# A change to a kernel

A Trainium2 kernel in raw Bass. Each change is traced through the code before it is run; then its result is given, and at the end why.

## The inputs

From the reference program:

~~~python
kernel_name = 'mk_macaron_d1_jaxref_r4_9a4957'
~~~

The reference program's inputs, by name, type and shape:

~~~text
L0_attn_x: float32 [4, 1024, 256]
L0_attn_ln_w: float32 [256]
L0_attn_ln_b: float32 [256]
L0_attn_W_in: float32 [256, 1120]
L0_attn_conv_w: float32 [4, 1, 544]
L0_attn_conv_b: float32 [544]
L0_attn_A_log: float32 [64]
L0_attn_Dp: float32 [64]
L0_attn_dt_bias: float32 [64]
L0_attn_rms_w: float32 [512]
L0_attn_W_out: float32 [512, 256]
L0_ffn_router_w: float32 [8, 256]
L0_ffn_w1: float32 [8, 256, 512]
L0_ffn_w2: float32 [8, 512, 256]
~~~

## The kernel

This version passes the check below. Parts that the changes do not touch are left out, as marked.

~~~python
import math
from contextlib import ExitStack
import concourse.bass as bass
from concourse import mybir
F32, F16 = mybir.dt.float32, mybir.dt.float16
U32, I32 = mybir.dt.uint32, mybir.dt.int32
ALU = mybir.AluOpType
ACT = mybir.ActivationFunctionType
AX = mybir.AxisListType
ds = bass.ds
P = 128
B, T, D = 4, 1024, 256
E, HID = 8, 512
QT = P // B
NT = B * T // P
KD, KH = D // P, HID // P
CAP = B * T + P
NS = 2 * NT + E
WSCALE = 64.0
EPS = 1e-5
DI, DS_, DC, NH = 512, 16, 4, 64
HP = DI // NH
# ... lines 23 to 32 stand in the diff
V_W = [KD, KD, (NB + 1) * DC, NB + 1, NB, NH, NH, NH]
V_OFF = [sum(V_W[:i]) for i in range(len(V_W) + 1)]
RUN = dict.fromkeys(("var", "rstd", "count_ps", "pad", "table", "slots"), 1)
RUN |= dict.fromkeys(("xh", "xh_free", "hi", "lo", "logit_ps", "dm", "ohb", "rank_ps", "scat_free", "ed", "xt_ps", "xt",
                      "slot", "drow_free", "yg_free", "gi"), NT)
RUN |= dict.fromkeys(("turned", "xin_free", "xth", "xth_free", "up", "h_free", "hr", "hq", "hh", "hh_free", "hl", "hl_free",
                      "down", "y_free", "ysb"), NS)
RUN |= {"ohacc": NT + 1, "padded": 16 * E, "scat": 32 * NT // NROW, "xin": 8 * NS, "yst": 8 * NS, "yg": 16 * NT, "xnew": 0}
TABLE_STEPS = 43
class Chain:
    def __init__(self, eng, sem, per_tile, before=0):
        self.eng, self.sem, self.per, self.before = eng, sem, per_tile, before
    def at(self, tile):
        self.base, self.n = tile * self.per + self.before * self.per, 0
    def link(self, ins):
        self.n += 1
        ins.then_inc(self.sem, 1)
        self.eng.wait_ge(self.sem, self.base + self.n)
    def done(self):
        assert self.n == self.per, (self.n, self.per)
def build(nc, a, out):
    with ExitStack() as ctx:
        def sb(name, shape, dt=F32):
            return ctx.enter_context(nc.sbuf_tensor(name, shape, dt))
        def sem(name):
            return ctx.enter_context(nc.semaphore(name))
        banks = [ctx.enter_context(nc.psum_tensor(f"bank{i}", [P, 512], F32)) for i in range(8)]
        X = sb("X", [P, NT * D])
        w1 = {h: sb(f"w1{h}", [P, E * KD * HID], F16) for h in "hl"}
        w2 = {h: sb(f"w2{h}", [P, E * KH * D], F16) for h in "hl"}
        rw = sb("rw", [P, KD * E])
        cst = sb("cst", [P, C_OFF[-1]])
        cst16 = sb("cst16", [P, 3 * P], F16)
        def const(i, n=None):
            return cst[:, C_OFF[i]:C_OFF[i] + (n or C_W[i])]
        ident = const(C_ID)
# ... lines 69 to 73 left out
        disp = nc.dram_tensor("disp", (E * CAP, 2 * D), F16, kind="Internal").ap()
        yrows = nc.dram_tensor("yrows", (NS * P, D), F32, kind="Internal").ap()
        arena = sb("arena", [P, ARENA])
        used = [0]
        def carve(cols, dt=F32, rows=P):
            n = cols * (1 if dt != F16 else 0) or cols // 2
            at, used[0] = used[0], used[0] + n
            assert used[0] <= ARENA, used[0]
            v = arena[0:rows, at:at + n]
            return v if dt == F32 else v.bitcast(dt)
        xh = [carve(D) for p in range(2)]
        drow = [carve(2 * D, F16) for p in range(NROW)]
        xT = [carve(D) for p in range(2)]
# ... lines 87 to 91 left out
        ohb = [sb(f"ohb{p}", [P, E], F16) for p in range(2)]
        ohacc = [sb(f"ohacc{p}", [P, E], F16) for p in range(2)]
        dm = [sb(f"dm{p}", [P, 1]) for p in range(2)]
        ed = [sb(f"ed{p}", [P, 1]) for p in range(2)]
        den = [sb(f"den{p}", [P, 2]) for p in range(2)]
        rk = [sb(f"rk{p}", [P, E]) for p in range(2)]
        junk = sb("junk", [P, 2 * E])
        slotf = [sb(f"slotf{p}", [P, 2]) for p in range(2)]
        sloti = [sb(f"sloti{p}", [P, 2], U32) for p in range(NROW)]
        slots = sb("slots", [P, 2 * NT], U32)
        slotd = sb("slotd", [P, 2 * NT])
        eidx = sb("eidx", [P, 2 * NT])
# ... lines 104 to 110 stand in the diff
        nti = sb("nti", [P, E], I32)
# ... lines 112 to 120 stand in the diff
        xTh = [carve(4 * P, F16) for p in range(2)]
        hr = [carve(HID) for p in range(2)]
        hq = [carve(HID) for p in range(2)]
# ... lines 124 to 129 stand in the diff
        yg = [[sb(f"yg{p}{j}", [P, D]) for j in range(2)] for p in range(2)]
        mv1 = [sb(f"mv1{p}", [P, 2]) for p in range(2)]
        st = [sb(f"st{p}", [P, 6]) for p in range(2)]
# ... lines 133 to 138 stand in the diff
        wdt = sb("wdt", [P, KD * NH])
        wo = sb("wo", [P, NB * D])
        vec = sb("vec", [P, V_OFF[-1]])
        negA = sb("negA", [P, NH])
        xm = sb("xm", [P, D])
        xn = sb("xn", [P, D])
        xnT = [sb(f"xnT{p}", [P, D]) for p in range(2)]
        U = [sb(f"U{p}", [P, (NB + 1) * B * (QT + DC - 1)]) for p in range(2)]
        cv = sb("cv", [P, (NB + 1) * P])
        th = sb("th", [P, (NB + 1) * P])
        bm = sb("bm", [B * DS_, P])
        cm = [sb(f"cm{p}", [B * DS_, P]) for p in range(2)]
        bt = [sb(f"bt{p}", [P, B * DS_]) for p in range(2)]
        cbr = sb("cbr", [P, QT])
        cb = [sb(f"cb{p}", [P, QT]) for p in range(2)]
        xs = [sb(f"xs{p}", [P, DI]) for p in range(2)]
        dtx = [sb(f"dtx{p}", [P, DI]) for p in range(2)]
# ... lines 156 to 161 stand in the diff
        dtxw = sb("dtxw", [P, DI])
        yi = [sb(f"yi{p}", [P, DI]) for p in range(2)]
        y1 = sb("y1", [P, DI])
        y2 = sb("y2", [P, DI])
        tz = sb("tz", [P, DI])
        gz = [sb(f"gz{p}", [P, DI]) for p in range(2)]
        G = sb("G", [P, DI])
        GT = carve(DI)
        xd = carve(DI)
# ... lines 171 to 174 left out
        def S(name):
            if name not in s:
                s[name] = sem(name)
            return s[name]
        def hold(eng, name):
            eng.sem_inc(S(f"held_{name}"), 1)
        def Xk(k):
            return X[:, ds(k * D, D)] if not isinstance(k, int) else X[:, k * D:(k + 1) * D]
        def row(t, k, n):
            return t[:, ds(k * n, n)]
        xv = a["x"].rearrange("b (k t) d -> k b t d", t=QT)
        ov = out.rearrange("b (k t) d -> k b t d", t=QT)
        NCHUNK = E * KD * HID // 2048
        def sync_load(sp):
            sp.dma_start(cst[:, :], a["consts"]).then_inc(S("const_in"), 16)
            sp.dma_start(cst16[:, :], a["consts16"]).then_inc(S("const_in"), 16)
            sp.dma_start(rw[:, :], a["router"].rearrange("(c p) e -> p c e", p=P)).then_inc(S("const_in"), 16)
            for b in range(B):
                sp.dma_start(X[b * QT:(b + 1) * QT, :].rearrange("t (k d) -> t k d", d=D),
                             a["x"][b].rearrange("(k t) d -> t k d", t=QT)).then_inc(S("x_in"), 16)
# ... lines 195 to 197 left out
            for v in views:
                for c in range(NCHUNK):
                    if n >= 2:
                        sp.wait_ge(S("stage_used"), n - 1)
                    for j in range(2):
                        sp.dma_start(stage[n % 2][:, j * 1024:(j + 1) * 1024].rearrange("p (c h) -> p c h", c=v[0].shape[1]),
                                     v[2 * c + j]).then_inc(S(f"stage_in{n % 2}"), 16)
                    n += 1
        def split_weights(dve, act):
            n = 0
            for w in (w1, w2):
                for c in range(NCHUNK):
                    hi, lo = (w[h][:, c * 2048:(c + 1) * 2048] for h in "hl")
                    if act:
                        act.wait_ge(S(f"stage_in{n % 2}"), 32 * (n // 2 + 1))
                        act.activation(hi, stage[n % 2][:, :], ACT.Copy, scale=WSCALE).then_inc(S("high_done"), 1)
                    else:
                        dve.wait_ge(S("high_done"), n + 1)
                        dve.scalar_tensor_tensor(out=lo, in0=stage[n % 2][:, :], scalar=WSCALE, in1=hi,
                                                 op0=ALU.mult, op1=ALU.subtract).then_inc(S("stage_used"), 1)
                    n += 1
        def stats(dve, r):
            ch = Chain(dve, S("stats_chain"), 3, r * NT)
            with dve.Fori(0, NT // 2) as i:
                for p in range(2):
                    k = i * 2 + p
                    ch.at(k)
                    ch.link(dve.bn_stats(st[p][:, :], Xk(k)))
                    hold(dve, "dve")
                    ch.link(dve.bn_aggr(mv1[p][:, :], st[p][:, :]))
                    ch.link(dve.tensor_copy(row(mv, k, 2), mv1[p][:, :]))
                    ch.done()
            v = mv[:, :].rearrange("p (k two) -> p k two", two=2)[:, :, 1]
            dve.tensor_scalar(var[:, :], v, EPS, None, ALU.add).then_inc(S("var"), 1)
# ... lines 232 to 240 stand in the diff
            dve.wait_ge(S("rstd"), 1 + r * RUN["rstd"])
            dve.memset(ohacc[0][:, :], 0.0).then_inc(S("ohacc"), 1)
            dve.wait_ge(S("const_in"), 48)
            if r == 0:
                dve.sem_inc(S("xh_free"), 2)
            def norm(k, p):
                dve.wait_ge(S("xh_free"), k + 1 + r * RUN["xh_free"])
                dve.tensor_scalar(xh[p][:, :], Xk(k), row(mv, k, 2)[:, 0:1], row(rstd, k, 1),
                                  ALU.subtract, ALU.mult).then_inc(S("xh"), 1)
            def low(k, q):
                p = q % 2
                dve.wait_ge(S("hi"), k + 1 + r * RUN["hi"])
                dve.tensor_tensor(drow[q][:, D:2 * D], xh[p][:, :], drow[q][:, 0:D], ALU.subtract)\
                    .then_inc(S("lo"), 1)
            def choose(k, q, more=True):
# ... lines 256 to 259 left out
                hold(dve, "dve")
                ch.link(dve.max(out=mx[p][:, :], in_=lg[p][:, :]))
                dve.tensor_tensor(dm[p][:, :], mx[p][:, 1:2], mx[p][:, 0:1], ALU.subtract).then_inc(S("dm"), 1)
                hold(dve, "dve")
                ch.link(dve.max_index(ix[p][:, :], mx[p][:, :], lg[p][:, :]))
                ch.link(dve.tensor_copy(ixf[p][:, :], ix[p][:, 0:2]))
                for j in range(2):
                    ch.link(dve.tensor_scalar(oh[p][:, j * E:(j + 1) * E], const(C_IOTA), ixf[p][:, j:j + 1], None,
# ... lines 268 to 276 left out
                ch.link(dve.tensor_tensor(rk[p][:, :], banks[4 + p][:, 0:E], const(C_ECAP), ALU.add))
# ... lines 278 to 302 left out
            c2 = Chain(dve, S("table_chain"), TABLE_STEPS, r)
            c2.at(0)
            c2.link(dve.tensor_copy(cnt[:, :], banks[4][:, 0:E]))
            c2.link(dve.tensor_tensor(pade[:, :], cnt[:, :], const(C_ECAP), ALU.add))
            c2.link(dve.tensor_scalar(pade[:, :], pade[:, :], const(C_TRI), None, ALU.add))
# ... lines 308 to 318 left out
            c2.link(dve.tensor_scalar(tcl[:, :], cst[0:1, C_OFF[C_TAB]:C_OFF[C_TAB] + NS], ntf[0:1, E:E + 1], None, ALU.min))
            pv = past[:, :].rearrange("o (t e) -> o t e", e=E)
            c2.link(dve.tensor_tensor(pv, tcl[:, :].unsqueeze(2).to_broadcast([1, NS, E]),
                                      cum[0:1, :].unsqueeze(1).to_broadcast([1, NS, E]), ALU.is_ge))
            c2.link(dve.tensor_reduce(tabf[:, 0:NS], pv, AX.X, ALU.add))
            c2.link(dve.tensor_tensor(pv, pv, skip[0:1, :].unsqueeze(1).to_broadcast([1, NS, E]), ALU.mult))
            c2.link(dve.tensor_reduce(tabf[:, NS:2 * NS], pv, AX.X, ALU.add))
            c2.link(dve.scalar_tensor_tensor(out=tabf[:, NS:2 * NS], in0=tcl[:, :], scalar=float(P),
                                             in1=tabf[:, NS:2 * NS], op0=ALU.mult, op1=ALU.add))
            c2.link(dve.tensor_copy(tabi[:, :], tabf[:, :]))
            dve.sem_inc(S("table"), 1)
            c2.link(dve.tensor_tensor(shift[:, :], cum[:, :], ntf[:, 0:E], ALU.subtract))
            c2.link(dve.scalar_tensor_tensor(out=shift[:, :], in0=shift[:, :], scalar=float(P), in1=const(C_ECAP),
                                             op0=ALU.mult, op1=ALU.subtract))
# ... lines 333 to 337 left out
        def route_act(act, r):
            if r == 0:
                act.sem_inc(S("drow_free"), NROW)
            def rows(k, q):
# ... lines 342 to 344 left out
                act.activation(drow[q][:, 0:D], xh[p][:, :], ACT.Copy).then_inc(S("hi"), 1)
                act.wait_ge(S("xt_ps"), k + 1 + r * RUN["xt_ps"])
                act.activation(xT[p][:, :], banks[p][:, 0:D], ACT.Copy).then_inc(S("xt"), 1)
# ... lines 348 to 351 left out
            def ratio(k, q):
                act.wait_ge(S("dm"), k + 1 + r * RUN["dm"])
                act.activation(ed[q % 2][:, :], dm[q % 2][:, :], ACT.Exp).then_inc(S("ed"), 1)
            def step(i, q):
                k = i * NROW + q
                rows(k + 1, (q + 1) % NROW)
                ratio(k, q)
                used(k + 1)
            rows(0, 0)
# ... lines 361 to 396 left out
        def route_pool(pool, r):
# ... lines 398 to 403 left out
            def send(i, q):
# ... lines 405 to 407 left out
                hold(pool, "pool")
# ... lines 409 to 412 left out
                    sent(i, q - 2)
                elif not isinstance(i, int):
                    sent(i - 1, q + 2)
            for q in range(NROW):
                send(0, q)
            with pool.Fori(1, NT // NROW) as i:
                for q in range(NROW):
                    send(i, q)
# ... lines 421 to 427 stand in the diff
        def experts_sync(sp, r):
            sp.wait_ge(S("padded"), 16 * E + r * RUN["padded"])
            sp.wait_ge(S("table"), 1 + r * RUN["table"])
            if r == 0:
                sp.sem_inc(S("xin_free"), 2)
            with sp.Fori(0, NS // 2) as i:
                for p in range(2):
                    t = i * 2 + p
                    at = sp.value_load(tabi[0:1, ds(t + NS, 1)], min_val=0, max_val=E * CAP - P)
                    sp.wait_ge(S("xin_free"), t + 1 + r * RUN["xin_free"])
                    sp.dma_start(xin[p][:, :], disp[ds(at, P), :]).then_inc(S(f"xin_{p}"), 16)
        def experts_store(pool, r):
            with pool.Fori(0, NS // 2) as i:
                for p in range(2):
                    t = i * 2 + p
                    pool.wait_ge(S("ysb"), t + 1 + r * RUN["ysb"])
                    pool.dma_start(yrows[ds(t * P, P), :], ysb[p][:, :]).then_inc(S(f"yst_{p}"), 16)
        def experts_pe(pe, r):
            pe.wait_ge(S("table"), 1 + r * RUN["table"])
            def turn(i, p, t):
                pe.wait_ge(S(f"xin_{p}"), i * 16 + 16 + r * RUN["xin"])
                pe.wait_ge(S("xth_free"), t + 1 + r * RUN["xth_free"])
                for c in range(4):
                    m = pe.transpose(banks[p].bitcast(F16)[:, c * P:(c + 1) * P], xin[p][:, c * P:(c + 1) * P], ident16)
# ... lines 452 to 465 left out
            def down(p, t, e):
                pe.wait_ge(S("hl"), t + 1 + r * RUN["hl"])
                pe.wait_ge(S("y_free"), t + 1 + r * RUN["y_free"])
                o = banks[4 + p][:, 0:D]
                for c in range(KH):
                    hi, lo = hh[p][:, c * P:(c + 1) * P], hl[p][:, c * P:(c + 1) * P]
                    for n, (x, w) in enumerate(((hi, "h"), (hi, "l"), (lo, "h"))):
                        mm = pe.matmul(o, x, w2[w][:, ds(e * (KH * D) + c * D, D)],
# ... lines 474 to 480 left out
            with pe.Fori(0, NS // 2 - 1) as i:
# ... lines 482 to 488 left out
            e0, e1 = expert(NS - 2), expert(NS - 1)
            up(1, NS - 1, e1)
            down(0, NS - 2, e0)
            down(1, NS - 1, e1)
        def experts_act(act, r):
            def relu(p, t):
                act.wait_ge(S("up"), t + 1 + r * RUN["up"])
                act.wait_ge(S("hl_free"), t + 1 + r * RUN["hl_free"])
                act.activation(hr[p][:, :], banks[2 + p][:, :], ACT.Relu, scale=1.0 / WSCALE).then_inc(S("hr"), 1)
# ... lines 498 to 501 left out
            def yout(p, t, i):
                act.wait_ge(S("down"), t + 1 + r * RUN["down"])
                act.sem_inc(S("hh_free"), 1)
                if not isinstance(i, int) or i:
                    act.wait_ge(S(f"yst_{p}"), i * 16 + r * RUN["yst"])
                act.activation(ysb[p][:, :], banks[4 + p][:, 0:D], ACT.Copy).then_inc(S("ysb"), 1)
# ... lines 508 to 520 left out
            with act.Fori(1, NS // 2 - 1) as i:
                pair(i)
            relu(1, NS - 1)
            yout(0, NS - 2, NS // 2 - 1)
            yout(1, NS - 1, NS // 2 - 1)
        def experts_dve(dve, r):
            def take(p, t):
                dve.wait_ge(S("turned"), t + 1 + r * RUN["turned"])
                dve.sem_inc(S("xin_free"), 1)
                dve.tensor_copy(xTh[p][:, :], banks[p].bitcast(F16)[:, 0:4 * P]).then_inc(S("xth"), 1)
            def low(p, t):
# ... lines 532 to 536 left out
                dve.tensor_tensor(hl[p][:, :], hq[p][:, :], hh[p][:, :], ALU.subtract).then_inc(S("hl"), 1)
# ... lines 538 to 542 left out
            with dve.Fori(0, NS // 2 - 1) as i:
# ... lines 544 to 547 left out
            low(1, NS - 1)
        def combine_pool(pool, r):
            for p in range(2):
                pool.wait_ge(S(f"yst_{p}"), 16 * (NS // 2) + r * RUN["yst"])
            pool.wait_ge(S("slots"), 1 + r * RUN["slots"])
            with pool.Fori(0, NT // 2) as i:
                for p in range(2):
                    k = i * 2 + p
                    pool.wait_ge(S("yg_free"), k + 1 + r * RUN["yg_free"])
                    hold(pool, "pool")
                    pool.tensor_copy(gi[p][:, :], row(slots, k, 2)).then_inc(S("gi"), 1)
                    pool.wait_ge(S("gi"), k + 1 + r * RUN["gi"])
                    hold(pool, "pool")
# ... lines 561 to 576 left out
        def heads(ap, n):
            return ap.unsqueeze(2).to_broadcast([ap.shape[0], NH, n])
        def by_head(ap):
            return ap.rearrange("p (h e) -> p h e", h=NH)
        def taps(p, lo, n):
            return U[p][:, :].rearrange("p (j b t) -> p j b t", b=B, t=QT + DC - 1)[:, :, :, lo:lo + n]
        def mamba_load(sp):
            for t, name in ((wz, "wz"), (wx, "wx"), (wbc, "wbc"), (wdt, "wdt"), (wo, "wo")):
# ... lines 585 to 590 stand in the diff
            turn(0, "ABC")
            turn(1, "ABCD")
            with eng.Fori(1, NT // 2 - 1) as n:
                turn(n * 2, "ABCD", 0)
                turn(n * 2 + 1, "ABCD", 1)
            turn(NT - 2, "BCD")
            turn(NT - 1, "CD")
            turn(NT, "D")
        def after(eng, name, count):
            if not isinstance(count, int) or count > 0:
                eng.wait_ge(S(name), count)
# ... lines 602 to 617 stand in the diff
            def combine(k, p):
                ca.at(k)
                dve.wait_ge(S(f"yg_{p}"), k * 16 + (32 - 16 * p))
                for j in range(2):
                    ca.link(dve.scalar_tensor_tensor(out=Xk(k), in0=yg[p][j][:, :], scalar=wts[:, ds(k * 2 + j, 1)],
                                                     in1=Xk(k), op0=ALU.mult, op1=ALU.add))
                dve.sem_inc(S("yg_free"), 1)
                ca.link(dve.bn_stats(ma[:, 0:6], Xk(k)))
                hold(dve, "dve")
                ca.link(dve.bn_aggr(ma[:, 6:8], ma[:, 0:6]))
                dve.tensor_scalar(ma[:, 8:9], ma[:, 7:8], EPS, None, ALU.add).then_inc(S("m_va"), 1)
            def norm(k, p):
                dve.wait_ge(S("m_ra"), k + 1)
                ca.link(dve.tensor_scalar(xm[:, :], Xk(k), ma[:, 6:7], ma[:, 9:10], ALU.subtract, ALU.mult))
                ca.link(dve.bn_stats(mb[:, 0:6], xm[:, :]))
                hold(dve, "dve")
                ca.link(dve.bn_aggr(mb[:, 6:8], mb[:, 0:6]))
                dve.tensor_scalar(mb[:, 8:9], mb[:, 7:8], EPS, None, ALU.add).then_inc(S("m_vb"), 1)
            def norm2(k, p):
# ... lines 637 to 639 left out
                dve.tensor_scalar(xn[:, :], xm[:, :], mb[:, 6:7], mb[:, 9:10], ALU.subtract, ALU.mult)\
                    .then_inc(S("m_xn"), 1)
            def dt_in(k, p):
                dve.wait_ge(S("m_dtp"), k + 1)
                dve.tensor_tensor(v, banks[0][:, 2 * P:2 * P + NH], vc(V_DTB), ALU.add).then_inc(S("m_v"), 1)
# ... lines 645 to 647 left out
            def dt_out(k, p):
                cb_.at(k)
                dve.wait_ge(S("m_e"), k + 1)
                cb_.link(dve.tensor_scalar(den_, e_, 2.0, None, ALU.add))
                cb_.link(dve.reciprocal(den_, den_))
                cb_.link(dve.tensor_tensor(s_, e_, den_, ALU.mult))
                cb_.link(dve.tensor_tensor(s2, s_, s_, ALU.mult))
                cb_.link(dve.tensor_scalar(q, s2, 1.0 / 15, None, ALU.mult))
                for c in (13, 11, 9, 7, 5, 3):
                    cb_.link(dve.scalar_tensor_tensor(out=q, in0=q, scalar=1.0 / c, in1=s2, op0=ALU.add, op1=ALU.mult))
                cb_.link(dve.scalar_tensor_tensor(out=l, in0=q, scalar=1.0, in1=s_, op0=ALU.add, op1=ALU.mult))
                cb_.link(dve.tensor_scalar(v, v, 0.0, None, ALU.max))
# ... lines 660 to 666 stand in the diff
                dve.wait_ge(S("m_U"), k + 1)
                dve.wait_ge(S("m_hist"), k + 1)
                for c in range(DC):
                    for j in range(NB + 1):
                        o = cv[:, j * P:(j + 1) * P].rearrange("p (b t) -> p b t", t=QT)
                        u = taps(p, c, QT)[:, j]
                        if c == 0:
                            m = dve.tensor_scalar(o, u, vc(V_CW, j * DC, 1), vc(V_CB, j, 1), ALU.mult, ALU.add)
# ... lines 675 to 679 left out
            def silu(k, p):
# ... lines 681 to 685 left out
                dve.tensor_tensor(bm[:, :], th[0:n, NB * P:], const(C_HALF)[0:n, :], ALU.mult).then_inc(S("m_g"), 1)
                dve.tensor_tensor(cm[p][:, :], th[n:2 * n, NB * P:], const(C_HALF)[n:2 * n, :], ALU.mult)\
                    .then_inc(S("m_g"), 1)
            def cbs(k, p):
# ... lines 690 to 692 left out
                dve.tensor_tensor(cb[p][:, :], cbr[:, :], const(C_QM), ALU.mult).then_inc(S("m_cb"), 1)
# ... lines 694 to 701 left out
            def carried(k, p):
                dve.wait_ge(S("m_ee"), k + 1)
                dve.tensor_tensor(by_head(dtxw[:, :]), by_head(dtx[p][:, :]), heads(ee[:, NH:2 * NH], HP), ALU.mult)\
                    .then_inc(S("m_dtxw"), 1)
                dve.wait_ge(S("m_inter"), k + 1)
                dve.tensor_tensor(by_head(yi[p][:, :]), by_head(banks[7][:, :]), heads(ee[:, 0:NH], HP), ALU.mult)\
                    .then_inc(S("m_yi"), 1)
            def state(k, p):
                dve.wait_ge(S("m_sp"), k + 1)
                dve.wait_ge(S("m_Hd"), k + 1)
                dve.tensor_tensor(Hs[:, :], Hs[:, :], banks[7][0:B * DS_, :], ALU.add).then_inc(S("m_state"), 1)
# ... lines 713 to 720 stand in the diff
                dve.wait_ge(S("m_t1"), k + 1)
                cd.link(dve.tensor_tensor(yi[p][:, :], yi[p][:, :], xd[:, :], ALU.add))
                dve.tensor_tensor(G[:, :], yi[p][:, :], gz[p][:, :], ALU.mult).then_inc(S("m_G"), 1)
            def finish(k, p):
                dve.wait_ge(S("m_o"), k + 1)
                dve.wait_ge(S("m_rr"), k + 1)
                cd.link(dve.scalar_tensor_tensor(out=Xk(k), in0=banks[5][:, 0:D], scalar=mss[:, 2:3], in1=Xk(k),
                                                 op0=ALU.mult, op1=ALU.add))
                dve.sem_inc(S("m_x"), 1)
                cd.done()
            def turn(i, parts, odd=None):
# ... lines 732 to 738 left out
                if "D" in parts:
# ... lines 740 to 752 left out
                if "D" in parts:
                    finish(i - 1, 1 - p)
                if "A" in parts:
                    dt_in(i + 2, p)
                if "B" in parts:
                    silu(i + 1, 1 - p)
                if "A" in parts:
                    dt_out(i + 2, p)
                if "B" in parts:
# ... lines 762 to 768 stand in the diff
            pool.memset(taps(1, QT, DC - 1), 0.0).then_inc(S("m_hist_set"), 1)
            pool.sem_inc(S("yg_free"), 2)
            def gather(k, p):
                pool.wait_ge(S("yg_free"), k + 1)
                hold(pool, "pool")
                pool.tensor_copy(gi[p][:, :], row(slots, k, 2)).then_inc(S("gi"), 1)
                pool.wait_ge(S("gi"), k + 1)
                hold(pool, "pool")
# ... lines 777 to 780 left out
            def power(sem_in, sem_out, ap_in, ap_out, k):
                pool.wait_ge(S(sem_in), k + 1)
                hold(pool, "pool")
                pool.tensor_tensor(ap_out, ap_in, mhalf[:, 0:1], ALU.pow).then_inc(S(sem_out), 1)
            def history(k, p):
                pool.wait_ge(S("m_U"), k) if not isinstance(k, int) or k else pool.wait_ge(S("m_hist_set"), 1)
                after(pool, "m_tap", (k - 1) * NTAP)
                hold(pool, "pool")
# ... lines 789 to 805 stand in the diff
                pool.tensor_tensor(by_head(Hs[:, :]), by_head(Hs[:, :]), heads(dd[:, :], HP), ALU.mult)\
                    .then_inc(S("m_Hd"), 1)
            def skip_path(k, p):
                after(pool, "m_G", k)
                hold(pool, "pool")
                pool.tensor_tensor(by_head(xd[:, :]), by_head(xs[p][:, :]), heads(vc(V_DP), HP), ALU.mult)\
                    .then_inc(S("m_xd"), 1)
            def add_moved(k, p):
                pool.wait_ge(S("m_xd"), k + 1)
                pool.wait_ge(S("m_y2"), k * (16 * NMOVE) + 16 * NMOVE)
                hold(pool, "pool")
                pool.tensor_tensor(xd[:, :], xd[:, :], y2[:, :], ALU.add).then_inc(S("m_t1"), 1)
            def rms(k, p):
                pool.wait_ge(S("m_ss"), k + 1)
                hold(pool, "pool")
# ... lines 821 to 823 left out
            def turn(i, parts, odd=None):
# ... lines 825 to 828 left out
                if "D" in parts:
                    skip_path(i - 1, 1 - p)
                if "C" in parts:
                    state(i, p)
                if "A" in parts:
                    power("m_va", "m_ra", ma[:, 8:9], ma[:, 9:10], i + 2)
                if "D" in parts:
                    add_moved(i - 1, 1 - p)
                if "A" in parts:
# ... lines 838 to 845 stand in the diff
            def move(k):
                after(sp, "m_t1", k)
                for j in range(4):
                    if j % 2 == 0:
                        sp.wait_ge(S("m_y1"), k * 2 + (j // 2 + 1))
                    for b in range(B):
                        sp.dma_start(y2[b * QT:(b + 1) * QT, j * P:(j + 1) * P], y1[j * QT:(j + 1) * QT, b * P:(b + 1) * P])\
                            .then_inc(S("m_y2"), 16)
            move(0)
# ... lines 855 to 861 stand in the diff
                act.wait_ge(S("m_xT"), k + 1)
                for c in range(KD):
                    m = act.activation(xnT[p][:, c * P:(c + 1) * P], banks[0][:, c * P:(c + 1) * P], ACT.Identity,
                                       scale=vc(V_LNW, c, 1), bias=vc(V_LNB, c, 1))
                m.then_inc(S("m_xnT"), 1)
            def channels(k, p):
                act.wait_ge(S("m_up"), k + 1)
                act.activation(taps(p, DC - 1, QT)[:, 0:NB], banks[1][:, :].rearrange("p (j b t) -> p j b t", b=B, t=QT),
                               ACT.Copy).then_inc(S("m_U1"), 1)
                act.activation(taps(p, DC - 1, QT)[:, NB], banks[2][:, 0:P].rearrange("p (b t) -> p b t", t=QT),
                               ACT.Copy).then_inc(S("m_U"), 1)
            def out_of_heads(k, p, g):
                after(act, "m_y2", k * (16 * NMOVE))
                act.wait_ge(S("m_intra"), k * 2 + (g + 1))
                for n in range(2):
                    for x in range(2):
                        j = 2 * g + x
                        o = y1[j * QT:(j + 1) * QT, :].rearrange("t (b r e) -> t r b e", b=B, e=HP)
                        u = banks[6 + n][j * QT:(j + 1) * QT, :].rearrange("t (r x b e) -> t r x b e", x=2, b=B, e=HP)
                        m = act.activation(o[:, n * 8:(n + 1) * 8], u[:, :, x], ACT.Copy)
                m.then_inc(S("m_y1"), 1)
            def turn(i, parts, odd=None):
                p = parity(i, odd)
                if "C" in parts:
                    act.wait_ge(S("m_ep"), i + 1)
                    act.activation(ee[:, :], banks[0][:, 0:2 * NH], ACT.Exp)
# ... lines 888 to 894 stand in the diff
                            for b in range(B):
                                m = act.activation(bd.rearrange("p (h b e) -> p h b e", b=B, e=HP)[:, :, b, :],
                                                   by_head(dtx[p][:, :]), ACT.Copy, scale=const(C_BM)[:, b:b + 1])
                            m.then_inc(S("m_bd"), 1)
                if "D" in parts:
                    act.wait_ge(S("m_G"), i)
                    act.activation(tz[:, :], G[:, :], ACT.Square, accum_out=mss[:, 0:1]).then_inc(S("m_ss"), 1)
                    act.wait_ge(S("m_GTp"), i)
                    for j in range(NB):
                        m = act.activation(GT[:, j * P:(j + 1) * P], banks[1][:, j * P:(j + 1) * P], ACT.Copy,
                                           scale=vc(V_RMS, j, 1))
                    m.then_inc(S("m_GT"), 1)
                if "C" in parts:
                    act.wait_ge(S("m_z"), i + 1)
                    after(act, "m_ss", i)
                    act.activation(tz[:, :], banks[3][:, :], ACT.Tanh, scale=0.5).then_inc(S("m_tz"), 1)
# ... lines 911 to 916 left out
                if "B" in parts:
                    act.wait_ge(S("m_tap"), (i + 2) * NTAP)
                    act.activation(th[:, :], cv[:, :], ACT.Tanh, scale=0.5).then_inc(S("m_th"), 1)
                if "A" in parts:
                    act.wait_ge(S("m_nab"), i + 3)
                    act.activation(dv[:, 2 * NH:3 * NH], dv[:, NH:2 * NH], ACT.Exp).then_inc(S("m_e"), 1)
                if "C" in parts:
                    out_of_heads(i, p, 1)
                if "B" in parts:
                    act.wait_ge(S("m_xsp"), i + 2)
                    after(act, "m_xd", i)
# ... lines 928 to 934 stand in the diff
                    ww = w[:, c * n + lo:c * n + lo + (n if tokens_first else P)]
                    m = pe.matmul(o, x if tokens_first else ww, ww if tokens_first else x, start=c == 0, stop=c == KD - 1)
                return m
            def gate_in(k, p):
                after(pe, "m_gz", k)
                proj(banks[3][:, :], wz, DI, 0, p, True).then_inc(S("m_z"), 1)
            def sums(k, p):
                pe.wait_ge(S("m_a"), k + 1)
                if not (isinstance(k, int) and k == NT - 1):
                    pe.wait_ge(S("m_v"), k + 2)
                pe.matmul(banks[0][:, 0:NH], const(C_INC), a_[p][:, :], start=True, stop=True)
                pe.matmul(banks[0][:, NH:2 * NH], const(C_GT), a_[p][:, :], start=True, stop=True)
                pe.matmul(banks[0][0:B * DS_, 2 * NH:3 * NH], const(C_BLK), a_[p][:, :], start=True, stop=True)\
                    .then_inc(S("m_ep"), 1)
            def inter(k, p):
                pe.wait_ge(S("m_state"), k + 1)
                after(pe, "m_y1", k * 2)
# ... lines 952 to 966 stand in the diff
                pe.matmul(banks[7][0:B * DS_, :], bt[p][:, :], dtxw[:, :], start=True, stop=True).then_inc(S("m_sp"), 1)
            def intra(k, p, g):
                if g == 0:
# ... lines 970 to 976 stand in the diff
                    n, c = r // 8, r % 8
                    m = pe.matmul(banks[6 + n][2 * g * QT:2 * (g + 1) * QT, c * 64:(c + 1) * 64], mv_[:, g, r], bv[:, g, r],
                                  start=True, stop=True)
                m.then_inc(S("m_intra"), 1)
            def turned_gate(k, p):
                pe.wait_ge(S("m_G"), k + 1)
                if not (isinstance(k, int) and k >= NT - 2):
                    pe.wait_ge(S("m_U1"), k + 3)
# ... lines 985 to 987 left out
            def project_out(k, p):
                pe.wait_ge(S("m_GT"), k + 1)
                if not (isinstance(k, int) and k == NT - 1):
                    pe.wait_ge(S("m_L"), k * 4 + 8)
                for j in range(NB):
                    m = pe.matmul(banks[5][:, 0:D], GT[:, j * P:(j + 1) * P], wo[:, j * D:(j + 1) * D],
                                  start=j == 0, stop=j == NB - 1)
                m.then_inc(S("m_o"), 1)
            def turned_norm(k, p):
                pe.wait_ge(S("m_xn"), k + 1)
                after(pe, "m_ee", k - 1)
# ... lines 999 to 1001 left out
            def project_in(k, p):
                pe.wait_ge(S("m_xnT"), k + 1)
                proj(banks[0][:, 2 * P:2 * P + NH], wdt, NH, 0, p, True).then_inc(S("m_dtp"), 1)
                after(pe, "m_cb", k - 1)
                proj(banks[2][:, 0:P], wbc, P, 0, p, False)
                after(pe, "m_GT", k - 3)
# ... lines 1008 to 1010 left out
            def turned_channels(k, p):
                pe.wait_ge(S("m_g"), k * 2 + 2)
                after(pe, "m_L", k * 4)
# ... lines 1014 to 1021 left out
            def turn(i, parts, odd=None):
# ... lines 1023 to 1029 left out
                if "D" in parts:
# ... lines 1031 to 1033 left out
                if "D" in parts:
# ... lines 1035 to 1046 left out
        def store_out(sp, r):
            for g in range(4):
                n = NT // 4
                sp.wait_ge(S("xnew"), 2 * n * (g + 1))
                for b in range(B):
                    sp.dma_start(out[b].rearrange("(k t) d -> t k d", t=QT)[:, g * n:(g + 1) * n, :],
                                 X[b * QT:(b + 1) * QT, g * n * D:(g + 1) * n * D].rearrange("t (k d) -> t k d", d=D))\
                        .then_inc(S("stored"), 16)
            sp.wait_ge(S("stored"), 16 * B * 4)
        block = ctx.enter_context(nc.Block())
        @block.sync
        def _(sp):
            sync_load(sp)
            mamba_load(sp)
            experts_sync(sp, 0)
            mamba_sync(sp)
            experts_sync(sp, 1)
            store_out(sp, 1)
# ... lines 1065 to 1101 left out
def constants():
    import numpy as np
    p = np.arange(P)[:, None]
    q = np.arange(P)[None, :]
    same = p // QT == q // QT
    parts = {
        C_ID: p == q,
        C_INC: same & (p <= q),
        C_GT: same & (p > q),
        C_BLK: p // QT == (np.arange(B * DS_)[None, :] // DS_),
        C_HALF: 0.5 * (p % (B * DS_) // DS_ == q // QT),
        C_QM: p % QT <= np.arange(QT)[None, :],
        C_BM: p // QT == np.arange(B)[None, :],
        C_IOTA: np.broadcast_to(np.arange(E)[None, :], (P, E)),
        C_ECAP: np.broadcast_to(CAP * np.arange(E)[None, :], (P, E)),
        C_TRI: p,
        C_TAB: np.broadcast_to(np.arange(NS)[None, :], (P, NS)),
# ... lines 1119 to 1131 stand in the diff
    cbias = g["attn_conv_b"][channels].reshape(NB + 1, P).T
    rows = [np.broadcast_to(g[n], (P, NH)) for n in ("attn_dt_bias", "attn_Dp", "attn_A_log")]
    vectors = np.concatenate([g["attn_ln_w"].reshape(KD, P).T, g["attn_ln_b"].reshape(KD, P).T, cw, cbias,
                              g["attn_rms_w"].reshape(NB, P).T] + rows, axis=1)
    arrays = {
        "x": g["attn_x"], "router": g["ffn_router_w"].T, "w1": g["ffn_w1"], "w2": g["ffn_w2"],
# ... lines 1138 to 1144 stand in the diff
    a = {k: nc.dram_tensor(f"in_{k}", v.shape, mybir.dt.from_np(v.dtype), kind="ExternalInput").ap()
         for k, v in arrays.items()}
    out = nc.dram_tensor("out", (B, T, D), F32, kind="ExternalOutput").ap()
    build(nc, a, out)
    r = run_bass_kernel_spmd(nc, [{f"in_{k}": v for k, v in arrays.items()}], core_ids=[0])
    return r.results[0]["out"]
~~~

## The check

Each version is built for the chip and then run in the instruction-level simulator with its race detector on. The run must end, and the outputs must be finite and agree with the reference within bounds. A version can fail by a data race, a semaphore race, a deadlock, NaN or inf, wrong values, a read of memory that it has not written, or a refusal by the build. The simulator fills memory that was never written with NaN and refuses most reads of bytes that still belong to an earlier tile.

## Change 1, to the kernel above

~~~diff
--- before.py
+++ after.py
@@ -23,10 +23,12 @@
 NB = DI // P
 C_ID, C_INC, C_GT, C_BLK, C_HALF, C_QM, C_BM, C_IOTA, C_ECAP, C_TRI, C_TAB = range(11)
 NROW = 4
-ARENA = 8 * 1024
+ARENA = 9 * 1024
 CLAMP = -110.0
 DOWN = 2.0 ** -20
 A_LOG_MAX = 88.0
+ASCALE = 128.0
+TG = 8
 C_W = [P, P, P, B * DS_, P, QT, B, E, E, 1, NS]
 C_OFF = [sum(C_W[:i]) for i in range(len(C_W) + 1)]
 V_LNW, V_LNB, V_CW, V_CB, V_RMS, V_DTB, V_DP, V_AL = range(8)
@@ -104,7 +106,6 @@
         eadd = sb("eadd", [P, 2 * NT])
         shift = sb("shift", [P, E])
         wts = sb("wts", [P, 2 * NT])
-        zrow = sb("zrow", [P, 2 * D], F16)
         cnt = sb("cnt", [P, E])
         pade = sb("pade", [P, E])
         padi = sb("padi", [P, E], U32)
@@ -112,9 +113,6 @@
         ntf = sb("ntf", [P, 2 * E])
         cum = sb("cum", [P, E])
         skip = sb("skip", [P, E])
-        tcl = sb("tcl", [1, NS])
-        past = sb("past", [1, NS * E])
-        tabf = sb("tabf", [1, 2 * NS])
         tabi = sb("tabi", [1, 2 * NS], I32)
         route_end = used[0]
         xin = [carve(2 * D, F16) for p in range(2)]
@@ -124,6 +122,10 @@
         hh = [carve(HID, F16) for p in range(2)]
         hl = [carve(HID, F16) for p in range(2)]
         ysb = [carve(D) for p in range(2)]
+        tcl = carve(NS, rows=1)
+        past = carve(NS * E, rows=1)
+        tabf = carve(2 * NS, rows=1)
+        zrow = carve(2 * D, F16)
         used[0] = route_end
         stage = [carve(2048) for p in range(2)]
         gi = [sb(f"gi{p}", [P, 2], U32) for p in range(2)]
@@ -133,6 +135,7 @@
         used[0] = 0
         R = [carve(NH * QT) for p in range(2)]
         bd = carve(NH * B * HP)
+        upto = carve(QT * P, F16)
         wz = sb("wz", [P, KD * DI])
         wx = sb("wx", [P, KD * DI])
         wbc = sb("wbc", [P, KD * P])
@@ -156,6 +159,7 @@
         dv = sb("dv", [P, 8 * NH])
         dt_ = [sb(f"dt{p}", [P, NH]) for p in range(2)]
         a_ = [sb(f"a{p}", [P, NH]) for p in range(2)]
+        a16 = [sb(f"a16{p}", [P, 2 * NH], F16) for p in range(2)]
         ee = sb("ee", [P, 2 * NH])
         dd = sb("dd", [B * DS_, NH])
         Hs = sb("Hs", [B * DS_, DI])
@@ -232,9 +236,9 @@
         def pool_rstd(pool, r):
             if r == 0:
                 pool.memset(mhalf[:, :], -0.5).then_inc(S("mhalf_set"), 1)
-                pool.memset(zrow[:, :], 0.0).then_inc(S("zrow_set"), 1)
             pool.wait_ge(S("mhalf_set"), 1)
             pool.wait_ge(S("var"), 1 + r * RUN["var"])
+            pool.memset(zrow[:, :], 0.0).then_inc(S("zrow_set"), 1)
             pool.tensor_tensor(rstd[:, :], var[:, :], mhalf[:, :], ALU.pow).then_inc(S("rstd"), 1)
         def route_dve(dve, r):
             ch = Chain(dve, S("route_chain"), 14, r * NT)
@@ -421,7 +425,7 @@
             for q in (NROW - 2, NROW - 1):
                 sent(NT // NROW - 1, q)
             pool.wait_ge(S("pad"), 1 + r * RUN["pad"])
-            pool.wait_ge(S("zrow_set"), 1)
+            pool.wait_ge(S("zrow_set"), 1 + r)
             for e in range(E):
                 pool.indirect_dma_start(disp, bass.IndirectOffsetOnAxis(ap=padi[:, e:e + 1], axis=0),
                                         zrow[:, :], None).then_inc(S("padded"), 16)
@@ -585,6 +589,7 @@
                 sp.dma_start(t[:, :].rearrange("p (c n) -> p c n", n=a[name].shape[1]),
                              a[name].rearrange("(c p) n -> p c n", p=P)).then_inc(S("m_in"), 16)
             sp.dma_start(vec[:, :], a["vectors"]).then_inc(S("m_in"), 16)
+            sp.dma_start(upto[:, :], a["upto"]).then_inc(S("m_in"), 16)
         def pipeline(eng, turn):
             turn(-2, "A")
             turn(-1, "AB")
@@ -602,16 +607,15 @@
         def parity(i, odd):
             return (i if odd is None else odd) % 2
         NTAP = DC * (NB + 1)
-        GRP = NH // 4 * QT
         def mamba_dve(dve):
-            dve.wait_ge(S("m_in"), 16 * 6)
+            dve.wait_ge(S("m_in"), 16 * 7)
             dve.memset(Hs[:, :], 0.0).then_inc(S("m_state"), 1)
             dve.tensor_scalar(negA[:, :], vc(V_AL), A_LOG_MAX, None, ALU.min).then_inc(S("m_alog"), 1)
             dve.wait_ge(S("m_expA"), 1)
             dve.tensor_scalar(negA[:, :], negA[:, :], -1.0, None, ALU.mult).then_inc(S("m_negA"), 1)
             dve.wait_ge(S("m_negA"), 1)
             ca = Chain(dve, S("m_chain_a"), 8)
-            cb_ = Chain(dve, S("m_chain_b"), 15)
+            cb_ = Chain(dve, S("m_chain_b"), 17)
             ce = Chain(dve, S("m_chain_e"), 3)
             cd = Chain(dve, S("m_chain_d"), 2)
             v, nab, e_, den_, s_, s2, q, l = (dv[:, n * NH:(n + 1) * NH] for n in range(8))
@@ -660,7 +664,11 @@
                 cb_.link(dve.scalar_tensor_tensor(out=dt_[p][:, :], in0=l, scalar=2.0, in1=v, op0=ALU.mult, op1=ALU.add))
                 cb_.link(dve.scalar_tensor_tensor(out=a_[p][:, :], in0=dt_[p][:, :], scalar=DOWN, in1=negA[:, :],
                                                   op0=ALU.mult, op1=ALU.mult))
-                dve.tensor_scalar(a_[p][:, :], a_[p][:, :], CLAMP * DOWN, 1.0 / DOWN, ALU.max, ALU.mult)\
+                cb_.link(dve.tensor_scalar(a_[p][:, :], a_[p][:, :], CLAMP * DOWN, 1.0 / DOWN, ALU.max, ALU.mult))
+                high, lowp = (a16[p][:, n * NH:(n + 1) * NH].rearrange("p (g r x) -> p g x r", g=2, x=2) for n in range(2))
+                av = a_[p].rearrange("p (g x r) -> p g x r", g=2, x=2)
+                cb_.link(dve.tensor_scalar(high, av, ASCALE, None, ALU.mult))
+                dve.scalar_tensor_tensor(out=lowp, in0=av, scalar=ASCALE, in1=high, op0=ALU.mult, op1=ALU.subtract)\
                     .then_inc(S("m_a"), 1)
                 cb_.done()
             def conv(k, p):
@@ -713,8 +721,8 @@
             def decays(k, p, lo):
                 for g in (lo, lo + 1):
                     dve.wait_ge(S("m_L"), k * 4 + (g + 1))
-                    u = R[p][:, g * GRP:(g + 1) * GRP].rearrange("p (h t) -> p h t", t=QT)
-                    dve.tensor_tensor(u, u, cb[p][:, :].unsqueeze(1).to_broadcast([P, NH // 4, QT]), ALU.mult)\
+                    u = R[p].rearrange("p (h t) -> p h t", t=QT)[:, :, g * TG:(g + 1) * TG]
+                    dve.tensor_tensor(u, u, cb[p][:, g * TG:(g + 1) * TG].unsqueeze(1).to_broadcast([P, NH, TG]), ALU.mult)\
                         .then_inc(S("m_M"), 1)
             def gate(k, p):
                 cd.at(k)
@@ -762,7 +770,7 @@
                     cbs(i + 1, 1 - p)
             pipeline(dve, turn)
         def mamba_pool(pool):
-            pool.wait_ge(S("m_in"), 16 * 6)
+            pool.wait_ge(S("m_in"), 16 * 7)
             pool.wait_ge(S("slots"), 1)
             for p in range(2):
                 pool.wait_ge(S(f"yst_{p}"), 16 * (NS // 2))
@@ -789,17 +797,6 @@
                 for j in range(NB + 1):
                     m = pool.tensor_copy(taps(p, 0, DC - 1)[:, j], taps(1 - p, QT, DC - 1)[:, j])
                 m.then_inc(S("m_hist"), 1)
-            def exponents(k, p):
-                pool.wait_ge(S("m_a"), k + 1)
-                after(pool, "m_intra", (k - 1) * 2)
-                hold(pool, "pool")
-                for g in range(4):
-                    n = NH // 8
-                    pairs = a_[p][:, (g // 2) * (NH // 2):(g // 2 + 1) * (NH // 2)].rearrange("p (x r) -> p r x", x=2)
-                    pool.tensor_tensor(R[p][:, g * GRP:(g + 1) * GRP].rearrange("p (r x t) -> p r x t", x=2, t=QT),
-                                       pairs[:, g % 2 * n:(g % 2 + 1) * n].unsqueeze(3).to_broadcast([P, n, 2, QT]),
-                                       const(C_QM).unsqueeze(1).unsqueeze(1).to_broadcast([P, n, 2, QT]), ALU.mult)\
-                        .then_inc(S("m_R"), 1)
             def state(k, p):
                 pool.wait_ge(S("m_yi"), k + 1)
                 hold(pool, "pool")
@@ -838,8 +835,6 @@
                     power("m_vb", "m_rb", mb[:, 8:9], mb[:, 9:10], i + 2)
                 if "D" in parts:
                     rms(i - 1, 1 - p)
-                if "B" in parts:
-                    exponents(i + 1, 1 - p)
             pipeline(pool, turn)
         NMOVE = B * 4
         def mamba_sync(sp):
@@ -855,7 +850,7 @@
             with sp.Fori(1, NT) as k:
                 move(k)
         def mamba_act(act):
-            act.wait_ge(S("m_in"), 16 * 6)
+            act.wait_ge(S("m_in"), 16 * 7)
             act.wait_ge(S("m_alog"), 1)
             act.activation(negA[:, :], negA[:, :], ACT.Exp).then_inc(S("m_expA"), 1)
             def normed(k, p):
@@ -888,7 +883,11 @@
                     act.activation(dd[:, :], banks[0][0:B * DS_, 2 * NH:3 * NH], ACT.Exp).then_inc(S("m_ee"), 1)
                     for g in range(4):
                         act.wait_ge(S("m_Lp"), i * 4 + (g + 1))
-                        act.activation(R[p][:, g * GRP:(g + 1) * GRP], banks[4 + g % 2][:, :], ACT.Exp).then_inc(S("m_L"), 1)
+                        if g == 0:
+                            after(act, "m_intra", (i - 1) * 2)
+                        act.activation(R[p].rearrange("p (h t) -> p t h", t=QT)[:, g * TG:(g + 1) * TG, :],
+                                       banks[4 + g % 2][:, :].rearrange("p (t h) -> p t h", h=NH), ACT.Exp, scale=1.0 / ASCALE)\
+                            .then_inc(S("m_L"), 1)
                         if g == 1:
                             act.wait_ge(S("m_dtx"), i + 1)
                             after(act, "m_intra", i * 2)
@@ -928,7 +927,7 @@
                     act.activation(xs[1 - p][:, :], banks[4][:, :], ACT.Copy, scale=0.5).then_inc(S("m_xs"), 1)
             pipeline(act, turn)
         def mamba_pe(pe):
-            pe.wait_ge(S("m_in"), 16 * 6)
+            pe.wait_ge(S("m_in"), 16 * 7)
             def proj(o, w, n, lo, xp, tokens_first):
                 for c in range(KD):
                     x = xnT[xp][:, c * P:(c + 1) * P]
@@ -952,15 +951,17 @@
                 pe.matmul(banks[7][:, :], cm[p][:, :], Hs[:, :], start=True, stop=True).then_inc(S("m_inter"), 1)
             def decays(k, p, gs):
                 for g in gs:
-                    pe.wait_ge(S("m_R"), k * 4 + (g + 1))
                     if g >= 2:
                         pe.wait_ge(S("m_L"), k * 4 + (g - 1))
                     elif g == 0:
                         pe.wait_ge(S("m_xs"), k + 1)
                     else:
                         after(pe, "m_x", k - 1)
-                    pe.matmul(banks[4 + g % 2][:, :], const(C_GT), R[p][:, g * GRP:(g + 1) * GRP], start=True, stop=True)\
-                        .then_inc(S("m_Lp"), 1)
+                    for t in range(g * TG, (g + 1) * TG):
+                        o = banks[4 + g % 2][:, (t - g * TG) * NH:(t - g * TG + 1) * NH]
+                        for n in range(2):
+                            m = pe.matmul(o, upto[:, t * P:(t + 1) * P], a16[p][:, n * NH:(n + 1) * NH], start=n == 0, stop=n == 1)
+                    m.then_inc(S("m_Lp"), 1)
             def state(k, p):
                 pe.wait_ge(S("m_yi"), k + 1)
                 pe.wait_ge(S("m_dtxw"), k + 1)
@@ -970,7 +971,7 @@
                     pe.wait_ge(S("m_bd"), k + 1)
                     pe.wait_ge(S("m_state"), k + 2)
                     after(pe, "m_y1", k * 2)
-                pe.wait_ge(S("m_M"), k * 4 + (2 * g + 2))
+                pe.wait_ge(S("m_M"), k * 4 + 4)
                 mv_ = R[p].rearrange("p (g r c) -> p g r c", g=2, c=2 * QT)
                 bv = bd.rearrange("p (g x r c) -> p g r x c", g=2, x=2, c=B * HP)
                 for r in range(NH // 4):
@@ -1119,13 +1120,16 @@
     }
     c32 = np.concatenate([np.asarray(parts[i], np.float32) for i in range(len(C_W))], axis=1)
     c16 = np.concatenate([p == q, p < q, np.ones((P, P), bool)], axis=1).astype(np.float16)
-    return np.ascontiguousarray(c32), c16
+    s_, t = np.arange(P)[None, None, :], np.arange(QT)[None, :, None]
+    r_ = np.arange(P)[:, None, None]
+    upto = (r_ // QT == s_ // QT) & (r_ > s_) & (r_ % QT <= t)
+    return np.ascontiguousarray(c32), c16, upto.reshape(P, QT * P).astype(np.float16)
 def kernel(**inputs):
     import numpy as np
     import concourse.bacc as bacc
     from concourse.bass_utils import run_bass_kernel_spmd
     g = {k.replace("L0_", ""): np.asarray(v) for k, v in inputs.items()}
-    c32, c16 = constants()
+    c32, c16, upto = constants()
     W = g["attn_W_in"]
     channels = np.concatenate([np.arange(DI), DI + np.arange(2 * DS_).reshape(2, 1, DS_).repeat(B, 1).ravel()])
     cw = g["attn_conv_w"][:, 0, channels].reshape(DC, NB + 1, P).transpose(2, 1, 0).reshape(P, -1)
@@ -1138,7 +1142,7 @@
         "wz": W[:, 0:DI], "wx": W[:, DI:2 * DI],
         "wbc": W[:, 2 * DI:][:, np.arange(2 * DS_).reshape(2, 1, DS_).repeat(B, 1).ravel()],
         "wdt": W[:, -NH:], "wo": g["attn_W_out"], "vectors": vectors,
-        "consts": c32, "consts16": c16,
+        "consts": c32, "consts16": c16, "upto": upto,
     }
     arrays = {k: np.ascontiguousarray(v) for k, v in arrays.items()}
     nc = bacc.Bacc("TRN2", target_bir_lowering=False, num_devices=1)
~~~

### Trace

1. The diff, hunk by hunk.
 - Constants: `ARENA` goes from 8192 to 9216 words; `ASCALE` and `TG = 8` are new.
 - Removed `sb` buffers: `zrow`, `tcl`, `past`, `tabf`. They are carved from `arena` after `ysb`.
 - `upto = carve(QT * P, F16)` is carved after `bd`, before `GT` and `xd`. `a16` is a new `sb` pair.
 - `pool_rstd`: the `zrow` memset moves after the `var` wait and runs every round; `zrow_set` is awaited at `1 + r`.
 - `mamba_load`: one more DMA, into `upto`; `m_in` waits go from 96 to 112.
 - `dt_out`: chain b goes from 15 to 17 links; `a16[p]` is written and the last write increments `m_a`.
 - DVE `decays`: slices by token instead of by head. Pool `exponents` and `m_R` are removed.
 - ACT: Exp reads banks 4 and 5, writes `R[p]` strided, and waits `m_intra` at g = 0.
 - PE `decays`: 16 fp16 matmuls per group into bank 4 or 5. `intra` waits `m_M` at `k * 4 + 4`.
 - Host: `upto` is built and passed.

2. Sizes: P=128, D=256, NT=32, NS=72, NH=64, QT=32, HP=8, HID=512. Arena positions in words, route side: `xh` 0 to 512, `drow` (four of 256) to 1536, `xT` to 2048. Some nearby lines are left out and may carve x more words, so `route_end` = 2048 + x. Then `xin` to 2560, `xTh` to 3072, `hr` to 4096, `hq` to 5120, `hh` to 5632, `hl` to 6144, `ysb` 6144 to 6656, `tcl` to 6728, `past` to 7304, `tabf` to 7448, `zrow` to 7704, all plus x. The assert in `carve` is met for small x.

3. Does `stage` cover the new carves? It restarts at `route_end` and takes 4096 words, 2048+x to 6144+x. That stops where `ysb` starts, so none of `tcl`, `past`, `tabf`, `zrow` is touched by the weight staging. Closed.

4. Mamba side, from 0: `R` two of 2048 to 4096, `bd` (64*4*8 = 2048) to 6144, `upto` (4096 fp16 = 2048 words) 6144 to 8192, `GT` to 8704, `xd` to 9216. This is exactly `ARENA`, so the build accepts it.

5. Who shares bytes with `upto`? Words 6144 to 8192 hold, on the route side with x = 0, all of `ysb`, `tcl`, `past`, `tabf` and `zrow`. The old code passed with 6656 + x ≤ 8192, so x ≤ 1536. For any x below 1536 at least the first `ysb` words, at 6144 + x, lie below 8192. For x below 744 `zrow` also overlaps.

6. When is `upto` written? The sync block begins with `sync_load(sp)`, `mamba_load(sp)`, `experts_sync(sp, 0)`, `mamba_sync(sp)`. The line `sp.dma_start(upto[:, :], a["upto"]).then_inc(S("m_in"), 16)` is in `mamba_load`, ahead of the whole first expert round. It waits for nothing of that round. The other targets of that function (`wz`, `vec` and so on) are `sb` tensors of their own, so early loading was harmless for them; `upto` is the first arena buffer loaded there.

7. Is its completion ordered with the round 0 writers? Pool: `pool.wait_ge(S("var"), 1 + ...)` then `pool.memset(zrow[:, :], 0.0)`. `var` comes from DVE statistics of X. DVE: `tcl`, `past`, `tabf` follow the table chain. ACT: `act.activation(ysb[p][:, :], ...)` waits `down`, and `yst_{p}` from the second pair on. None of the printed waits here names `m_in`; its printed waits are those at the head of `mamba_dve`, `mamba_pool`, `mamba_act` and `mamba_pe`.

8. Could the sync queue give the order indirectly? `experts_sync` issues `xin` DMAs after the `upto` DMA, and `down` depends on them. The Trainium skill's DMA page says that DMAs through one engine or queue are not ordered in completion and that only the full semaphore increment says the data landed. By the same page each engine's increment lands after that engine's earlier writes, so the `xin` count may still cover `upto` ahead of `ysb`. For `zrow` not even that path exists: its memset precedes the padding scatter that `experts_sync` waits for. So the DMA write of `upto` and the writes of `zrow` or `tcl` are unordered writes to the same bytes. This suspicion does not close.

9. Even with a lucky time order the data is lost. Round 0 runs t = 0 to 71 and each store passes through `ysb` on every partition; the PE later reads `upto[:, t * P:(t + 1) * P]` in mamba. Tokens t = 0 to 7 span words 6144 to 6656, which is `ysb` with x = 0, so they would be y values instead of a 0/1 mask. Nothing reloads `upto`.

10. Reads on the other side: the DVE reads of `tabf` and the scatter that reads `zrow` also conflict with the `upto` DMA if it lands late. They have the same cause.

11. `m_in` count: five weights, `vec`, `upto` give 7 * 16 = 112, equal to the four changed waits. Closed.

12. `zrow_set`: one increment per round, awaited at 1 and at 2. The round 1 memset follows `var` of round 1, hence statistics over the final X, and each X tile passes `finish`, which waits `m_o` from the PE. PE matmuls complete in program order, so every `upto` read has ended. Closed.

13. Chain b: the clamp becomes a link and `high` adds one, 15 + 2 = 17. The last instruction is unlinked, as before. `lowp` reads `high` after its link wait. Closed. Values: at most 110 * 128 = 14080 in magnitude, inside fp16.

14. Head order: `high` maps (g x r) of `a_` to (g r x), which is the order that the old `exponents` wrote. PSUM column (t, h) is read as `p t h` and lands at h * 32 + t in `R[p]`. `intra` reads (g r c) with c = 64, that is x and t. Consistent.

15. PSUM: each o is 64 columns, eight fill a bank of 512. A pair runs `start` then accumulate before the next t starts, so clearing the bank's bits breaks no open sum. Bank 4 for g = 2 waits `m_L` at 4k + 1, the Exp of g = 0. Closed.

16. `R` reuse and `m_R`: Exp at g = 0 waits `m_intra` for tile i - 1, which covers the last reader of `R[p]`, tile i - 2. The in-place product waits `m_L`, and `intra` now waits all four `m_M`, needed since each head spans all four token groups. The only printed wait on `m_R` is removed with its increments. PE `decays` takes `a16` after `sums` waited `m_a`; the order of those calls is in omitted lines.

17. Weighing. The build should accept the kernel. The first fault met is the unordered pair of writes, early in the run: the `upto` DMA from `mamba_load` against the first feed-forward round's arena writes, `zrow` and the table rows. It needs no particular schedule, as no wait covers it. The overwritten mask would give wrong or non-finite values only later, in mamba. The forecast is a data race.

Verdict before the run: it fails with a data race (chance of passing: 3 in 100).

### Result

The version was refused by the build.

~~~text
AssertionError: scalar_tensor_tensor: in1 lowers to [[128, 128], [32, 2], [1, 2], [2, 16]], which has 3 free dimensions of more than one element; the compiler back end takes at most two besides the partition dimension (contiguous dimensions merge: slice or rearrange the operand so that they do, or issue one scalar_tensor_tensor per outer index) (the compiler back end: "ScalarTensorTensor instruction requires 2D or 3D inputs")
  line 771, in mamba_dve: pipeline(dve, turn)
  line 594, in pipeline: turn(-2, "A")
  line 768, in turn: dt_out(i + 2, p)
  line 671, in dt_out: dve.scalar_tensor_tensor(out=lowp, in0=av, scalar=ASCALE, in1=high, op0=ALU.mult, op1=ALU.subtract)\
~~~

## Trying a fix

The message concerns `in1=high` of the last instruction in `dt_out`. The change's rearrangement `p (g r x) -> p g x r` gives [32, 2], [1, 2], [2, 16]: half g, pair member x, pair r. No neighbouring dimensions merge, so three free dimensions remain against a limit of two. `lowp` has the same shape; `av` is contiguous. Fixing g leaves two dimensions, so one instruction per g serves; the extra link makes 18. No other printed `scalar_tensor_tensor` has this shape.

Steps 7 and 9 show a second fault that the refusal hid: `upto` is loaded before round 0 uses its arena bytes. Its load must follow both full `yst_{p}` counts, at the head of `mamba_sync`. A separate buffer would enlarge SBUF use, which the change's carving avoids.

~~~diff
--- before.py
+++ after.py
@@ -590,5 +590,4 @@
                              a[name].rearrange("(c p) n -> p c n", p=P)).then_inc(S("m_in"), 16)
             sp.dma_start(vec[:, :], a["vectors"]).then_inc(S("m_in"), 16)
-            sp.dma_start(upto[:, :], a["upto"]).then_inc(S("m_in"), 16)
         def pipeline(eng, turn):
             turn(-2, "A")
@@ -616,5 +615,5 @@
             dve.wait_ge(S("m_negA"), 1)
             ca = Chain(dve, S("m_chain_a"), 8)
-            cb_ = Chain(dve, S("m_chain_b"), 17)
+            cb_ = Chain(dve, S("m_chain_b"), 18)
             ce = Chain(dve, S("m_chain_e"), 3)
             cd = Chain(dve, S("m_chain_d"), 2)
@@ -669,6 +668,8 @@
                 av = a_[p].rearrange("p (g x r) -> p g x r", g=2, x=2)
                 cb_.link(dve.tensor_scalar(high, av, ASCALE, None, ALU.mult))
-                dve.scalar_tensor_tensor(out=lowp, in0=av, scalar=ASCALE, in1=high, op0=ALU.mult, op1=ALU.subtract)\
-                    .then_inc(S("m_a"), 1)
+                cb_.link(dve.scalar_tensor_tensor(out=lowp[:, 0], in0=av[:, 0], scalar=ASCALE, in1=high[:, 0],
+                                                  op0=ALU.mult, op1=ALU.subtract))
+                dve.scalar_tensor_tensor(out=lowp[:, 1], in0=av[:, 1], scalar=ASCALE, in1=high[:, 1],
+                                         op0=ALU.mult, op1=ALU.subtract).then_inc(S("m_a"), 1)
                 cb_.done()
             def conv(k, p):
@@ -839,4 +840,7 @@
         NMOVE = B * 4
         def mamba_sync(sp):
+            for p in range(2):
+                sp.wait_ge(S(f"yst_{p}"), 16 * (NS // 2))
+            sp.dma_start(upto[:, :], a["upto"]).then_inc(S("m_in"), 16)
             def move(k):
                 after(sp, "m_t1", k)
~~~

Each half now has two free dimensions, and the chain counts 18. The two `yst_{p}` totals of 576 follow every round 0 use of `ysb`; `padded` and `table`, awaited earlier on the same queue, cover `zrow` and the table rows. `m_in` still reaches 112. The remaining risk is the call order in the left-out PE `turn`: `intra` for g = 0 waits for all four products and would deadlock if issued before `decays` of groups 2 and 3. Passing is somewhat likelier than not. Chance of passing: 62 in 100.

The patched version passed the check.

The run confirms that both halves build and that the simulator meets no deadlock or race in the patched version, which was not run on a chip. The patch cures the fault. It gives up the load of `upto` during the first feed-forward round, now held until both `yst_{p}` totals arrive. The race itself appeared in no run, since both repairs were tried together, so the move of the load is not proven necessary by a run.

## Why change 1 failed

The deciding rule comes from the message: for this instruction the back end takes at most two free dimensions of more than one element, counted after contiguous neighbours merge. `av` keeps the order (g x r), so it merges into one run of 64. The preceding `tensor_scalar` writes the same `high` and was not refused. Before the change `dt_out` wrote `a_` flat, and Pool's `exponents` did the reordering in a `tensor_tensor`.

On a chip. The build refuses this version, so no program exists and nothing reaches a chip.

The trace in hindsight. The false step is 17, "The build should accept the kernel", and with it the forecast of a data race: arena space and chain b's link count had been tested against the build, in steps 2, 4 and 13, but not the free dimensions of the new operands. Step 14 is true of the head order, which the repair keeps, but it did not write out the steps and counts of the operand. Step 13 closed the same instruction on chain count, link wait and range alone.

Step 16 also misnumbers a wait: `after(act, "m_intra", (i - 1) * 2)` covers tiles up to i - 2, not i - 1. Its conclusion holds, since i - 2 is the last reader of that `R[p]`.

The race named in steps 5 to 10 rests on the printed lines, but no run had the halves split and the early load kept. The patched version removes its condition by loading `upto` after the stores of round 0. Even if real, it could not be met first, because the build comes before any simulation.

To carry over. When a change gives a `scalar_tensor_tensor` a rearranged operand, write out each operand's step and count, merge contiguous neighbours, and check that at most two free dimensions of more than one element remain before weighing any runtime fault.
